# A change to a kernel

A Trainium2 kernel in raw Bass. Each change is traced through the code before it is run; then its result is given, and at the end why.

## The inputs

The reference program's inputs, by name, type and shape:

~~~text
x: float32 [3125, 256]
src: int32 [100000]
dst: int32 [100000]
edge_attr_128: float32 [100000, 128]
edge_weight: float32 [100000]
edge_weight_n2: float32 [100000]
L0_gnn_W1: float32 [256, 256]
L0_gnn_W2: float32 [256, 256]
L1_gnn_Wn: float32 [256, 256]
L1_gnn_bn: float32 [256]
L1_gnn_We: float32 [256, 128]
L1_gnn_be: float32 [256]
L1_gnn_attn: float32 [1, 1, 256]
L2_gnn_gamma: float32 [256]
L2_gnn_beta: float32 [256]
L2_gnn_W_in: float32 [256, 256]
L2_gnn_b_in: float32 [256]
L2_gnn_W_out: float32 [256, 256]
L2_gnn_b_out: float32 [256]
L2_gnn_W_x2i: float32 [512, 512]
L2_gnn_b_x2i: float32 [512]
L2_gnn_W_h2h: float32 [256, 512]
L3_gnn_W_conv: float32 [256, 128]
L3_gnn_b_conv: float32 [128]
L3_gnn_W_lin: float32 [128, 64]
L3_gnn_b_lin: float32 [64]
L3_gnn_W_dec1: float32 [64, 128]
L3_gnn_b_dec1: float32 [128]
L3_gnn_W_dec2: float32 [128, 256]
L3_gnn_b_dec2: float32 [256]
~~~

## The kernel

This version passes the check below. Parts that the changes do not touch are left out, as marked.

~~~python
import concourse.bass as bass
from concourse import mybir
from contextlib import ExitStack
fp32 = mybir.dt.float32
bf16 = mybir.dt.bfloat16
i32 = mybir.dt.int32
ALU = mybir.AluOpType
ACT = mybir.ActivationFunctionType
AX = mybir.AxisListType
ds = bass.ds
N = 3125
E = 100000
D = 256
DE = 128
P = 125
NB = N // P
EC = E // P
# ... lines 18 to 29 left out
F = 8
SRC, DST, WIN, WOUT, EDGE = range(5)
# ... lines 32 to 35 left out
class Steps:
    def __init__(self, sems, unroll, amount=1, i0=0, head=0):
        self.sems, self.unroll, self.amount, self.i0, self.head = sems, unroll, amount, i0, head
    def begin(self, eng):
        if self.i0 == 0:
            for sem in self.sems:
                eng.sem_inc(sem, self.head)
    def begin_with_dma(self, pool, k):
        if self.i0 == 0:
            for sem in self.sems:
                pool.dma_start(k["spare"][k["spare_rows"]:k["spare_rows"] + 1, :], k["ones"][0:1, :]).then_inc(sem, self.head)
                k["spare_rows"] += 1
    def from_turn(self, i0):
        return Steps(self.sems, self.unroll, self.amount, i0, self.head)
    def sem(self, j):
        return self.sems[j % len(self.sems)]
# ... lines 52 to 54 left out
    def after(self, eng, i, j):
        eng.wait_ge(self.sem(j), (self._count(i, j) + 1) * self.amount + self.head)
    def freed(self, eng, i, j):
        eng.wait_ge(self.sem(j), self._count(i, j) * self.amount + self.head)
class Chain:
    def __init__(self, eng, sem, start=0):
        self.eng, self.sem, self.start, self.n = eng, sem, start, 0
# ... lines 62 to 65 left out
class Scope:
# ... lines 67 to 70 left out
    def sb(self, name, shape, dt=fp32):
        return self.ctx.enter_context(self.nc.sbuf_tensor(f"{self.tag}_{name}", shape, dt))
    def ps(self, name, shape, dt=fp32):
        return self.ctx.enter_context(self.nc.psum_tensor(f"{self.tag}_{name}", shape, dt))
    def sem(self, name):
        self.sems.append(self.ctx.enter_context(self.nc.semaphore(f"{self.tag}_{name}")))
        return self.sems[-1]
# ... lines 78 to 81 left out
    def steps(self, name, slots=2, unroll=5, amount=1, head=0):
        return Steps([self.sem(f"{name}{s}") for s in range(slots)], unroll, amount, head=head)
# ... lines 84 to 89 left out
def phase_order(nc, k, src, dst, w_in, w_out, edge_attr, we, be, attn):
    ctx = ExitStack()
    with ctx:
# ... lines 93 to 95 left out
        pay = s.sb("pay", [P, EC, 4])
# ... lines 97 to 99 left out
        we_sb = s.sb("we_sb", [128, 2, DE])
        bec = s.sb("bec", [128, 2])
        vrow = s.sb("vrow", [P, DE])
        becol = s.sb("becol", [P, 1])
# ... lines 104 to 107 left out
        with ExitStack() as inner:
# ... lines 109 to 139 left out
            with nc.Block() as block:
# ... lines 141 to 185 left out
                def _(dve):
# ... lines 187 to 193 left out
                    for raw, blk, f in ((raws, sblk, SRC), (rawd, dblk, DST)):
# ... lines 195 to 198 left out
                        chain(v.scalar_tensor_tensor(pay[:, :, f], blk[:, :], -float(P), node[:, :], ALU.mult, ALU.add))
# ... lines 200 to 218 left out
                    chain(v.tensor_scalar(turns[:, :], turns[:, :], MAGIC, None, ALU.add))
                    chain(v.tensor_scalar(k["group_start"][0:1, 30:31], turns[:, :], -MAGIC, None, ALU.add))
                    chain(v.tensor_copy(g0[:, :], pK[0:NB, 256:257]))
                    chain(v.tensor_tensor(first[:, :], inc[:, :], nch[:, :], ALU.subtract))
                    chain(v.scalar_tensor_tensor(first[:, :], g0[:, :].to_broadcast([NB, NB]), float(G), first[:, :], ALU.mult, ALU.add))
                    chain(v.tensor_scalar(base[:, :], first[:, :], float(L), None, ALU.mult))
                    for q in range(NB):
                        chain(v.scalar_tensor_tensor(acc[:, :], ioc[:, :], first[:, q:q + 1], acc[:, :], ALU.is_ge, ALU.add))
                    dve.sem_inc(listed, 1)
                    dve.wait_ge(vdone, 1)
                    chain(v.tensor_copy(vrow[:, :], pK[0:P, 384:512]))
                    chain(v.tensor_copy(becol[:, :], pM[0:P, 256:257]))
                    for h in range(4):
                        w = NCA // 4
                        dve.wait_ge(rowed, h + 1)
                        chain(v.tensor_copy(row[:, h * w:(h + 1) * w], pR[0:1, (h % 2) * 512:(h % 2) * 512 + w]))
                        dve.sem_inc(packed, 1)
                    chain(v.tensor_scalar(row[:, :], row[:, :], -1.0, None, ALU.add))
                    chain(v.tensor_scalar(rq[:, :], row[:, :], -float(NB // 2), 1.0 / NB, ALU.add, ALU.mult))
                    chain(v.tensor_scalar(rq[:, :], rq[:, :], MAGIC, None, ALU.add))
                    chain(v.tensor_scalar(rq[:, :], rq[:, :], -MAGIC, None, ALU.add))
                    chain(v.scalar_tensor_tensor(row[:, :], rq[:, :], -float(NB), row[:, :], ALU.mult, ALU.add))
                    chain(v.tensor_scalar(k["tile_at"][:, :], row[:, :], float(TS), None, ALU.mult))
                    chain(v.tensor_scalar(k["parts_at"][SRC][:, :], row[:, :], 3.0, None, ALU.mult))
                    chain(v.tensor_scalar(k["parts_at"][DST][:, :], rq[:, :], 3.0, None, ALU.mult))
                @block.scalar
                def _(act):
                    act.wait_ge(loaded, 7 * 16)
                    nc.scalar.copy(pay[:, :, WIN], win[:, :])
                    nc.scalar.copy(pay[:, :, WOUT], wout[:, :])
                    for t in range(2):
                        act.wait_ge(turned, t + 1)
                        nc.scalar.copy(keyt[:, t, :, :], pT[0:100, 8 * t:8 * t + 8, 0:P]).then_inc(copied, 1)
                @block.tensor
                def _(pe):
                    t_ = nc.tensor
                    pe.wait_ge(spread, 1)
                    for t in range(2):
                        t_.matmul(pK[0:P, 384:512], attnb[:, t, :], we_sb[:, t, :], start=(t == 0), stop=(t == 1))
                    for t in range(2):
                        ins = t_.matmul(pM[0:P, 256:257], attnb[:, t, :], bec[:, t:t + 1], start=(t == 0), stop=(t == 1))
                    ins.then_inc(vdone, 1)
                    pe.wait_ge(keyed, 1)
                    for t, what in enumerate((key, dblk)):
                        for q in range(8):
                            ins = t_.transpose(pT[0:100, 8 * t + q, 0:P], what[:, 100 * q:100 * q + 100], k["ident"][0:P, 0:P])
                        ins.then_inc(turned, 1)
                    pe.wait_ge(hot, 2)
                    t_.matmul(pM[0:4 * NB, 0:4 * NB], k["zeros_bf"][0:P, 0:4 * NB], k["zeros_bf"][0:P, 0:4 * NB],
                              start=True, stop=False, skip_group_check=True)
                    with pe.Fori(0, EC // 8) as i:
                        for j in range(2):
                            c = 8 * i + 4 * j
                            t_.matmul(pM[0:4 * NB, 0:4 * NB], ohd[:, ds(c, 4), :].rearrange("p a b -> p (a b)"),
                                      ohs[:, ds(c, 4), :].rearrange("p a b -> p (a b)"),
                                      start=False, stop=False, skip_group_check=True)
                    t_.matmul(pM[0:4 * NB, 0:4 * NB], k["zeros_bf"][0:P, 0:4 * NB], k["zeros_bf"][0:P, 0:4 * NB],
                              start=False, stop=True, skip_group_check=True).then_inc(counted, 1)
                    pe.wait_ge(m4ed, 1)
                    for j in range(4):
                        ins = t_.matmul(pK[0:NB, 0:NB], k["ident"][0:4 * NB, NB * j:NB * j + NB],
                                        m4[:, NB * j:NB * j + NB], start=(j == 0), stop=(j == 3))
                    ins.then_inc(summed, 1)
                    pe.wait_ge(grouped, 1)
                    t_.matmul(pK[0:1, 128:128 + NB + 1], grp[:, :], ptri[:, 0:NB + 1], start=True, stop=True)
                    t_.matmul(pK[0:NB, 256:257], ptri[:, 0:NB], grp[:, :], start=True, stop=True).then_inc(prefixed, 1)
                    pe.wait_ge(listed, 1)
                    for h in range(4):
                        w = NCA // 4
                        if h >= 2:
                            pe.wait_ge(packed, h - 1)
                        t_.matmul(pR[0:1, (h % 2) * 512:(h % 2) * 512 + w], k["ones"][0:NB, 0:1],
                                  acc[:, h * w:(h + 1) * w], start=True, stop=True).then_inc(rowed, 1)
            clear_semaphores(nc, a)
        with ExitStack() as inner:
            b = Scope(nc, inner, "put")
            C = k["columns"]
            rows = b.sb("rows", [P, 2, C * P])
            drow = b.sb("drow", [NB, 2, C * P])
            ohdT = b.sb("ohdT", [NB, 2, C * P])
# ... lines 299 to 305 stand in the diff
            col = b.sb("col", [P, 2, C])
            pos = b.sb("pos", [P, 2, C])
            chk = b.sb("chk", [P, 2, C])
            index = b.sb("index", [P, 2, C], i32)
            stage = [b.sb(f"stage{h}", [P, C, F]) for h in range(2)]
            pK = b.ps("pK", [128, 512])
            pL = b.ps("pL", [128, 2, 512])
            loaded = b.steps("loaded", 2, 2, 16)
            hot = b.steps("hot", 2, 2, head=1)
# ... lines 315 to 326 stand in the diff
                    keys_v = k["key_rows"].rearrange("(g c) p -> g (c p)", c=C)
                    dblk_v = k["dblk_rows"].rearrange("(g c) p -> g (c p)", c=C)
                    ea_v = edge_attr.rearrange("(p c) k -> p c k", p=P)
                    with sp.Fori(0, EC // C // 2) as i:
                        for h in range(2):
                            ranked.freed(sp, i, h)
                            hot.freed(sp, i, h)
                            g = 2 * i + h
                            sp.dma_start(rows[:, h, :], keys_v[ds(g, 1), :].to_broadcast([P, C * P])).then_inc(loaded.sem(h), 16)
                            sp.dma_start(drow[:, h, :], dblk_v[ds(g, 1), :].to_broadcast([NB, C * P])).then_inc(loaded.sem(h), 16)
                            sp.dma_start(ea[:, h, :, :], ea_v[:, ds(g * C, C), :]).then_inc(loaded.sem(h), 16)
                @block.vector
                def _(dve):
                    v = nc.vector
                    for h in range(2):
                        v.memset(stage[h][:, :, :], 0.0).then_inc(cleared, 1)
                    dve.wait_ge(cleared, 2)
                    for step in (hot, ranked, placed):
                        step.begin(dve)
                    with dve.Fori(0, EC // C // 2) as i:
                        for h in range(2):
                            g = 2 * i + h
                            chain = Chain(dve, dve_chain, g * PER)
                            dve.wait_ge(loaded.sem(h), 48 * i + 48)
                            looked.freed(dve, i, h)
                            v.tensor_scalar(ohdT[:, h, :], drow[:, h, :], iop[0:NB, :], None, ALU.is_equal)
                            v.tensor_tensor(ohd[:, h, :, :], dblk[:, ds(g * C, C)].unsqueeze(2).to_broadcast([P, C, NB]),
                                            io25[:, :].unsqueeze(1).to_broadcast([P, C, NB]), ALU.is_equal)
                            chain(v.tensor_tensor(ohs[:, h, :, :], sblk[:, ds(g * C, C)].unsqueeze(2).to_broadcast([P, C, NB]),
                                                  io25[:, :].unsqueeze(1).to_broadcast([P, C, NB]), ALU.is_equal))
                            dve.sem_inc(hot.sem(h), 1)
                            for j in range(C):
# ... lines 359 to 369 stand in the diff
                            chain(v.tensor_reduce(pos[:, h, :], hit[:, h, :, :], AX.X, ALU.add))
                            chain(v.tensor_tensor(pos[:, h, :], pos[:, h, :], rank[:, h, :], ALU.add))
                            chain(v.tensor_scalar(chk[:, h, :], pos[:, h, :], -(L - 1) / 2.0, 1.0 / L, ALU.add, ALU.mult))
                            chain(v.tensor_scalar(chk[:, h, :], chk[:, h, :], MAGIC, None, ALU.add))
                            chain(v.tensor_scalar(chk[:, h, :], chk[:, h, :], -MAGIC, None, ALU.add))
                            chain(v.scalar_tensor_tensor(pos[:, h, :], chk[:, h, :], -float(L), pos[:, h, :], ALU.mult, ALU.add))
                            chain(v.scalar_tensor_tensor(index[:, h, :], pos[:, h, :], float(NCA), chk[:, h, :], ALU.mult, ALU.add))
                            assert chain.n == PER, chain.n
                            dve.sem_inc(placed.sem(h), 1)
# ... lines 379 to 384 stand in the diff
                            looked.freed(act, i, h)
                            for j in range(C):
# ... lines 387 to 393 stand in the diff
                    looked.begin(pe)
                    t_.matmul(pK[0:NB, 0:NB], k["ident"][0:NB, 0:NB], base[:, :], start=True, stop=False,
                              skip_group_check=True).then_inc(counted, 1)
                    with pe.Fori(0, EC // C // 2) as i:
                        for h in range(2):
                            g = 2 * i + h
                            hot.after(pe, i, h)
                            placed.freed(pe, i, h)
                            for j in range(C):
                                pe.wait_ge(copied, g * C + j + 1)
                                t_.matmul(pK[0:NB, 0:NB], ohd[:, h, j, :], ohs[:, h, j, :], start=False, stop=False,
                                          skip_group_check=True).then_inc(counted, 1)
                                ins = t_.matmul(pL[0:P, h, NB * j:NB * j + NB], ohdT[:, h, j * P:(j + 1) * P], pre[:, h, j, :],
                                                start=True, stop=True)
                            ins.then_inc(looked.sem(h), 1)
                @block.gpsimd
                def _(pool):
                    sent.begin_with_dma(pool, k)
                    with pool.Fori(0, EC // C // 2) as i:
                        for h in range(2):
                            placed.after(pool, i, h)
                            staged.after(pool, i, h)
                            pool.sem_inc(passed, 1)
                            for j in range(C):
                                nc.gpsimd.indirect_dma_start(
                                    slots, bass.IndirectOffsetOnAxis(index[:, h, j:j + 1], 0),
                                    stage[h][:, j, :], None).then_inc(sent.sem(h), 16)
                    for h in range(2):
                        sent.freed(pool, EC // C // 2, h)
            clear_semaphores(nc, b)
class Norm:
    CHAINED = 5
    def __init__(self, s):
        self.stats, self.mv = s.sb("stats", [P, 2, 6]), s.sb("mv", [P, 2, 2])
        self.ve, self.sd, self.rs = s.sb("ve", [P, 2]), s.sb("sd", [P, 2]), s.sb("rs", [P, 2])
        self.shifted = s.steps("shifted")
        self.rooted = s.steps("rooted")
        self.passed = s.sem("passed")
    def on_dve(self, nc, dve, chain, i, j, r, y):
        h, v = j % 2, nc.vector
        chain(v.bn_stats(self.stats[:, h, :], r))
        dve.sem_inc(self.passed, 1)
        chain(v.bn_aggr(self.mv[:, h, :], self.stats[:, h, :]))
        chain(v.tensor_scalar(self.ve[:, h:h + 1], self.mv[:, h, 1:2], EPS, None, ALU.add))
        dve.sem_inc(self.shifted.sem(j), 1)
        self.rooted.after(dve, i, j)
        chain(v.reciprocal(self.rs[:, h:h + 1], self.sd[:, h:h + 1]))
        chain(v.tensor_scalar(y, r, self.mv[:, h, 0:1], self.rs[:, h:h + 1], ALU.subtract, ALU.mult))
    def on_act(self, nc, act, i, j):
        h = j % 2
        self.shifted.after(act, i, j)
        nc.scalar.activation(self.sd[:, h:h + 1], self.ve[:, h:h + 1], ACT.Sqrt).then_inc(self.rooted.sem(j), 1)
def load_rows(sp, rows, sem):
    for tile, vector in rows:
        sp.dma_start(tile[:, :], vector.partition_broadcast(P)).then_inc(sem, 16)
def group_range(eng, k, d):
    g0 = eng.value_load(k["group_start"][0:1, ds(d, 1)], min_val=0, max_val=NG - 1)
    g1 = eng.value_load(k["group_start"][0:1, ds(d + 1, 1)], min_val=1, max_val=NG)
    return g0, g1
def tiles_of(ps):
    return ps[0:P, 0:NB * TS].rearrange("p (s q) -> p s q", q=TS)
def word(k, c, f):
    return k["edges"][:, ds(c, 1), f:f + 1].rearrange("p a b -> p (a b)")
def turns_of(eng, k):
    return eng.value_load(k["group_start"][0:1, 30:31], min_val=1, max_val=NT)
class Offsets:
    def __init__(self, eng, s, name, table, most):
        self.eng, self.table, self.most = eng, table, most
        self.regs = s.registers(eng, name)
    def load(self, g):
        self.eng.load(self.regs, self.table[0:1, ds(G * g, G)])
    def some(self, a, b):
        return [self.eng.snap(r, min_val=0, max_val=self.most) for r in self.regs[a:b]]
def zero_tiles(nc, k, ps, a=0, b=7):
    for q in range(a, b):
        nc.tensor.matmul(ps[:, 512 * q:512 * q + 512], k["zeros_bf"][:, 0:128], k["zeros_bf"][:, :], start=True, stop=False,
                         skip_group_check=True)
class Ring:
    def __init__(self, s, parts):
        self.parts = parts
# ... lines 474 to 503 left out
def phase_adjacency(nc, k):
    ctx = ExitStack()
    with ctx:
# ... lines 507 to 518 left out
        with nc.Block() as block:
# ... lines 520 to 554 left out
            def _(act):
                for sem in stored:
                    act.sem_inc(sem, 16)
                with act.Fori(0, NB // 5) as i:
                    for j in range(5):
# ... lines 560 to 564 left out
                        for a, b in ((0, 16), (16, NB)):
                            nc.scalar.copy(T[:, j % 2, a:b, :], tiles_of(ps)[:, a:b, 0:P]).then_inc(moved, 1)
# ... lines 567 to 622 left out
def phase_lookup(nc, k, tag, part, values, per_turn, finish, prepare=None):
    ctx = ExitStack()
    with ctx:
# ... lines 626 to 636 left out
        looked = s.steps("looked", 2, 2, head=1)
        finished = s.steps("finished", 2, 2, head=1)
        ended = s.sem("ended")
        with nc.Block() as block:
# ... lines 641 to 644 left out
            def _(pe):
# ... lines 646 to 671 left out
                looked.begin(pe)
# ... lines 673 to 679 left out
            def _(act):
                with act.Fori(0, turns_of(act, k)) as i:
                    for j in range(RING):
# ... lines 683 to 686 left out
                        else:
                            looked.after(act, i, 0)
                        nc.scalar.copy(turned[:, j % 2, :], pt[0:P, j % 2, :]).then_inc(copied, 1)
            @block.vector
            def _(dve):
# ... lines 692 to 702 left out
                finished.begin(dve)
                n = chain.n
                with dve.Fori(0, turns_of(dve, k)) as i:
                    for h in range(2):
                        g = RING * i + 2 * h
                        chain = Chain(dve, chain_sem, n + (2 * i + h) * per_turn)
                        looked.after(dve, i, h)
                        chain(v.tensor_reduce(z[:, h, :], pz[0:L, h, 0:6 * G].rearrange("p (c t) -> p c t", t=3), AX.X, ALU.add))
# ... lines 711 to 714 left out
def phase_greatest(nc, k, logit, negated):
    ctx = ExitStack()
    with ctx:
# ... lines 718 to 729 left out
        with nc.Block() as block:
# ... lines 731 to 734 left out
            def _(dve):
# ... lines 736 to 743 left out
                with dve.Fori(0, NB) as d:
# ... lines 745 to 757 left out
                    v.tensor_reduce(tops[:, ds(d, 1), :].rearrange("p a n -> p (a n)"),
                                    top(d).rearrange("p (c n) -> p n c", n=P), AX.X, ALU.max).then_inc(joined, 1)
                dve.sem_inc(read, RING)
                dve.wait_ge(turned, 1)
                v.tensor_reduce(greatest[:, :], ps[0:P, 0:NB * L].rearrange("p (b l) -> p b l", l=L), AX.X, ALU.max).then_inc(ended, 1)
# ... lines 763 to 770 left out
            def _(act):
                def lower(d):
                    nc.scalar.copy(top(d), floor[:, :]).then_inc(lowered, 1)
# ... lines 774 to 795 left out
def phase_weighted(nc, k, tag, by_dst, table, width, weight, make, attention=None):
    ctx = ExitStack()
    with ctx:
# ... lines 799 to 806 left out
        left_ready, right_ready, used = (s.steps(n, PARTS, PARTS, head=1) for n in ("left", "right", "used"))
# ... lines 808 to 810 left out
        multiplied, added = (None, None) if by_dst else (s.steps("multiplied", 2, pairs), s.steps("added", 2, pairs))
# ... lines 812 to 814 left out
        if attention:
            logit, negated = attention
            far, power = s.sb("far", [L, 2, G * P], bf16), s.sb("power", [L, PARTS, W, P])
            measured, powered = s.sem("measured"), s.steps("powered", PARTS, PARTS, head=1)
# ... lines 819 to 834 left out
        with nc.Block() as block:
# ... lines 836 to 840 left out
            def _(pe):
                t_ = nc.tensor
                def multiply(d, h, after_last):
# ... lines 844 to 852 left out
                    for r in range(pairs):
                        if r == 1:
                            pe.wait_ge(last_moved, after_last)
                        if not isinstance(d, int) or d + r // 2 > 0:
                            added.freed(pe, d, r)
# ... lines 858 to 861 left out
                def step(d, h, n):
# ... lines 863 to 865 left out
                    if n == 2 and not by_dst:
                        added.freed(pe, d - 1, 1)
                    zero_tiles(nc, k, ps)
                    with pe.Fori(g0, g1) as g:
                        at.load(g)
                        for f in range(PARTS):
                            if W * f % 4 == 0:
                                four = at.some(W * f, W * f + 4)
                            left_ready.after(pe, g, f)
                            right_ready.after(pe, g, f)
# ... lines 876 to 883 left out
                used.begin(pe)
# ... lines 885 to 887 left out
            def _(act):
                def widen(g):
                    r = act.snap(g % RING, min_val=0, max_val=RING - 1)
                    act.wait_ge(ring.arrived, g + 1)
                    for f in range(PARTS):
                        used.freed(act, g, f)
                        nc.scalar.copy(left[:, f, :, :].rearrange("p c n -> p (c n)"), ring.slot(r, lf, W * f, W * f + W)
                                       ).then_inc(left_ready.sem(f), 1)
                        if attention:
                            powered.after(act, g, f)
                            nc.scalar.activation(right[:, f, :, :], power[:, f, :, :], ACT.Exp).then_inc(right_ready.sem(f), 1)
                def take(d):
                    act.wait_ge(summed, d + 1)
                    nc.scalar.copy(hooks["rows"](act, d), product(0)).then_inc(read, 1)
                def step(d, h, n):
# ... lines 903 to 910 left out
                    nc.scalar.copy(T[h][:, 0:half, :], tiles_of(ps)[:, 0:half, 0:P]).then_inc(moved, 1)
                    if n == 2 and by_dst:
                        hooks["act"](act, d - 2)
                left_ready.begin(act)
                if attention:
                    right_ready.begin(act)
# ... lines 917 to 923 left out
            def _(dve):
                v = nc.vector
                def add(d):
                    for r in range(pairs):
                        out = hooks["sum"][:, 2 * r:min(2 * r + 2, NB), :].rearrange("p b n -> p (b n)")
                        multiplied.after(dve, d, r)
                        v.tensor_tensor(out, out, product(r, out.shape[-1]), ALU.add).then_inc(added.sem(r), 1)
# ... lines 931 to 955 left out
                def step(d, h, n):
# ... lines 957 to 968 left out
                    if n > 0:
                        if n == 2:
                            for f in range(2):
                                added.freed(dve, d - 1, f)
                        add(d - 1)
                hooks["start"](dve)
                if attention:
                    powered.begin(dve)
                    dve.sem_inc(measured, 1)
                    measure(0)
                else:
                    right_ready.begin(dve)
# ... lines 981 to 985 left out
                else:
                    for f in range(2):
                        added.freed(dve, NB - 1, f)
# ... lines 989 to 994 left out
def phase_attended(nc, k, x1, x2, attention):
    PER = 9
    def make(s):
# ... lines 998 to 1014 left out
        def dve(dve, d):
            v = nc.vector
            den, stats, mv, ve, sd, rs, r, y = (b[n][:, :] for n in ("den", "stats", "mv", "ve", "sd", "rs", "r", "y"))
            chain = Chain(dve, chain_sem, d * PER)
# ... lines 1019 to 1034 left out
            assert chain.n == PER, chain.n
# ... lines 1036 to 1066 left out
def phase_gemm(nc, k, tag, src, kc, weights, width, out, out_width, rows, chained, epilogue, prepare=None):
# ... lines 1068 to 1070 left out
    st = {n: steps.from_turn(i0) for n, steps in k["gemm_steps"].items()}
    with ctx:
# ... lines 1073 to 1082 left out
        with nc.Block() as block:
# ... lines 1084 to 1093 left out
            def _(pool):
                st["stored"].begin_with_dma(pool, k)
                with pool.Fori(0, 5) as i:
                    for j in range(5):
                        st["finished"].after(pool, i, j)
# ... lines 1099 to 1102 left out
            def _(act):
                st["copied"].begin(act)
                with act.Fori(0, 5) as i:
                    for j in range(5):
                        st["turned"].after(act, i, j)
                        st["multiplied"].freed(act, i, j)
                        nc.scalar.copy(xt[:, j % 2, :, :], pt[:, j % 2, 0:kc * 128].rearrange("p (t q) -> p t q", q=128)[:, :, 0:P]
                                       ).then_inc(st["copied"].sem(j), 1)
            @block.tensor
            def _(pe):
                t_ = nc.tensor
                def turn(i, j):
                    st["loaded"].after(pe, i, j)
# ... lines 1116 to 1119 left out
                def multiply(i, j):
                    st["copied"].after(pe, i, j)
# ... lines 1122 to 1126 left out
                for n in ("turned", "multiplied"):
                    st[n].begin(pe)
# ... lines 1129 to 1135 left out
            def _(dve):
                dve.wait_ge(ready, n_ready)
                st["finished"].begin(dve)
                if prepare:
                    prepare(dve, y, prepared)
                with dve.Fori(0, 5) as i:
                    for j in range(5):
                        b = 5 * i + j
                        chain = Chain(dve, chain_sem, b * chained)
                        st["multiplied"].after(dve, i, j)
# ... lines 1146 to 1150 left out
def phase_apply(nc, k, tag, table, width, out, rows, chained, epilogue, resid=None, norm=False):
# ... lines 1152 to 1154 left out
    st = {n: steps.from_turn(i0) for n, steps in k["apply_steps"].items()}
    with ctx:
# ... lines 1157 to 1159 left out
        X = s.sb("X", [P, NB, D]) if resid is not None else None
# ... lines 1161 to 1167 left out
        with nc.Block() as block:
            @block.sync
            def _(sp):
                sp.dma_start(H[:, :, :], table.rearrange("b p n -> p b n")).then_inc(ready, 16)
                if resid is not None:
                    sp.dma_start(X[:, :, :], resid.rearrange("b p n -> p b n")).then_inc(ready, 16)
# ... lines 1174 to 1180 left out
            def _(pool):
                st["stored"].begin_with_dma(pool, k)
                with pool.Fori(0, 5) as i:
                    for j in range(5):
                        st["finished"].after(pool, i, j)
# ... lines 1186 to 1189 left out
            def _(pe):
                pe.wait_ge(ready, n_ready)
                st["summed"].begin(pe)
                with pe.Fori(0, 5) as i:
                    for j in range(5):
                        st["loaded"].after(pe, i, j)
# ... lines 1196 to 1207 left out
            def _(dve):
                dve.wait_ge(ready, n_ready)
                st["finished"].begin(dve)
                with dve.Fori(0, 5) as i:
                    for j in range(5):
                        b = 5 * i + j
                        chain = Chain(dve, chain_sem, b * chained)
                        st["summed"].after(dve, i, j)
# ... lines 1216 to 1219 left out
                        epilogue(dve, chain, i, j, b, t, y[:, j % 2, :], tiles, at(X) if X is not None else None, nm)
# ... lines 1221 to 1223 left out
def phase_attention(nc, k, x1, x2):
    with ExitStack() as ctx:
# ... lines 1226 to 1229 left out
        def to_logits(dve, chain, z, g):
            c = G * g
            chain(v.tensor_tensor(z, z, k["edges"][:, ds(c, 2 * G), EDGE], ALU.add))
# ... lines 1233 to 1238 left out
def phase_batch_norm(nc, k, x2, gamma, beta):
    ctx = ExitStack()
    with ctx:
        s = Scope(nc, ctx, "bn")
        X, Q = s.sb("X", [P, NB, D]), s.sb("Q", [P, NB, D])
# ... lines 1244 to 1248 left out
        with nc.Block() as block:
            @block.sync
            def _(sp):
                sp.dma_start(X[:, :, :], x2.rearrange("b p n -> p b n")).then_inc(loaded, 16)
# ... lines 1253 to 1257 left out
            def _(pe):
                pe.wait_ge(loaded, 48)
                for q in range(NB):
                    ins = nc.tensor.matmul(pm[:, :], k["ones"][0:P, :], X[:, q, :], start=(q == 0), stop=(q == NB - 1))
# ... lines 1262 to 1267 left out
            def _(act):
                act.wait_ge(centred, 1)
                nc.scalar.activation(Q[:, :, :], X[:, :, :], ACT.Square).then_inc(squared, 1)
# ... lines 1271 to 1273 left out
            def _(dve):
# ... lines 1275 to 1280 left out
                v.tensor_tensor(X[:, :, :], X[:, :, :], wide(mean), ALU.subtract).then_inc(centred, 1)
# ... lines 1282 to 1286 left out
                chain(v.tensor_tensor(Q[:, :, :], X[:, :, :], wide(scale), ALU.mult))
                v.tensor_tensor(Q[:, :, :], Q[:, :, :], wide(bt), ALU.add).then_inc(done, 1)
        clear_semaphores(nc, s)
def phase_gates(nc, k, x2, w_x2i, b_x2i, w_h2h, x3):
    ctx = ExitStack()
    KC = 3 * D // 128
    with ctx:
# ... lines 1294 to 1297 left out
        X, Hn = s.sb("X", [P, NB, D]), s.sb("Hn", [P, NB, D])
        bias = s.sb("bias", [P, 2 * D])
# ... lines 1300 to 1308 left out
        biased, gated = s.steps("biased"), s.steps("gated", head=1)
        PER = 5 + Norm.CHAINED
        with nc.Block() as block:
            @block.sync
            def _(sp):
                sp.dma_start(w[:, 0:4, :], w_x2i.rearrange("(t c) n -> c t n", c=128)).then_inc(ready, 16)
                sp.dma_start(w[:, 4:6, :], w_h2h.rearrange("(t c) n -> c t n", c=128)).then_inc(ready, 16)
                load_rows(sp, [(bias, b_x2i)], ready)
                sp.dma_start(X[:, :, :], x2.rearrange("b p n -> p b n")).then_inc(ready, 16)
# ... lines 1318 to 1323 left out
            def _(pool):
                with pool.Fori(0, 5) as i:
                    for j in range(5):
                        finished.after(pool, i, j)
# ... lines 1328 to 1331 left out
            def _(pe):
                t_ = nc.tensor
                def turn(i, j):
                    loaded.after(pe, i, j)
# ... lines 1336 to 1340 left out
                with pe.Fori(0, 5) as i:
                    turn(i, 0)
                    for j in range(5):
                        if j < 4:
                            turn(i, j + 1)
                        copied.after(pe, i, j)
# ... lines 1347 to 1351 left out
            def _(act):
                def copy(i, j):
                    turned.after(act, i, j)
                    multiplied.freed(act, i, j)
                    nc.scalar.copy(xt[:, j % 2, :, :], pt[:, j % 2, 0:KC * 128].rearrange("p (t q) -> p t q", q=128)[:, :, 0:P]
                                   ).then_inc(copied.sem(j), 1)
                gated.begin(act)
                with act.Fori(0, 5) as i:
                    copy(i, 0)
                    for j in range(5):
                        if j < 4:
                            copy(i, j + 1)
                        biased.after(act, i, j)
# ... lines 1365 to 1369 left out
            def _(dve):
                v = nc.vector
                dve.wait_ge(ready, 80)
                with dve.Fori(0, 5) as i:
                    for j in range(5):
                        b, h = 5 * i + j, j % 2
                        chain = Chain(dve, chain_sem, b * PER)
                        at = (lambda A: A[:, ds(b, 1), :].rearrange("p a n -> p (a n)"))
                        multiplied.after(dve, i, j)
                        gated.freed(dve, i, j)
                        chain(v.tensor_tensor(pre[:, h, :], po[0:P, h, :], bias[:, :], ALU.add))
                        dve.sem_inc(biased.sem(j), 1)
                        gated.after(dve, i, j)
# ... lines 1383 to 1386 left out
                        chain(v.tensor_tensor(r[:, h, :], r[:, h, :], at(X), ALU.add))
                        stored.freed(dve, i, j)
                        nm.on_dve(nc, dve, chain, i, j, r[:, h, :], y[:, h, :])
                        assert chain.n == PER
                        dve.sem_inc(finished.sem(j), 1)
        clear_semaphores(nc, s)
def phase_decoder(nc, k, h3, w_lin, b_lin, w_dec1, b_dec1, w_dec2, b_dec2, x3, out):
    ctx = ExitStack()
    HID0, HID1 = w_lin.shape
    with ctx:
# ... lines 1397 to 1401 left out
        X = s.sb("X", [P, NB, D])
# ... lines 1403 to 1410 left out
        lined, z_ready, decoded, d_ready = (s.steps(n, head=1) for n in ("lined", "z_ready", "decoded", "d_ready"))
        PER = 2 + Norm.CHAINED
        with nc.Block() as block:
            @block.sync
            def _(sp):
# ... lines 1416 to 1421 left out
                sp.dma_start(X[:, :, :], x3.rearrange("b p n -> p b n")).then_inc(ready, 16)
# ... lines 1423 to 1427 left out
            def _(pool):
                with pool.Fori(0, 5) as i:
                    for j in range(5):
                        finished.after(pool, i, j)
# ... lines 1432 to 1435 left out
            def _(pe):
                t_ = nc.tensor
                def turn(i, j):
                    loaded.after(pe, i, j)
# ... lines 1440 to 1442 left out
                lined.begin(pe)
                decoded.begin(pe)
                with pe.Fori(0, 5) as i:
                    turn(i, 0)
                    for j in range(5):
# ... lines 1448 to 1450 left out
                        copied.after(pe, i, j)
                        z_ready.freed(pe, i, j)
                        t_.matmul(pz[0:HID1, h, 0:P], wl[:, :], ht[:, h, :], start=True, stop=True).then_inc(lined.sem(j), 1)
                        z_ready.after(pe, i, j)
                        d_ready.freed(pe, i, j)
                        t_.matmul(pd[0:HID0, h, 0:P], w1[:, :], zt[:, h, :], start=True, stop=True).then_inc(decoded.sem(j), 1)
                        d_ready.after(pe, i, j)
# ... lines 1458 to 1460 left out
            def _(act):
                act.wait_ge(ready, 16 * 7)
                z_ready.begin(act)
                d_ready.begin(act)
                with act.Fori(0, 5) as i:
                    for j in range(5):
                        h = j % 2
                        turned.after(act, i, j)
                        lined.freed(act, i, j)
                        nc.scalar.copy(ht[:, h, :], pt[:, h, 0:P]).then_inc(copied.sem(j), 1)
                        lined.after(act, i, j)
                        decoded.freed(act, i, j)
                        nc.scalar.activation(zt[:, h, :], pz[0:HID1, h, 0:P], ACT.Identity, bias=bl[:, :]).then_inc(z_ready.sem(j), 1)
                        decoded.after(act, i, j)
                        multiplied.freed(act, i, j)
                        nc.scalar.activation(dt[:, h, :], pd[0:HID0, h, 0:P], ACT.Relu, bias=b1[:, :]).then_inc(d_ready.sem(j), 1)
                        nm.on_act(nc, act, i, j)
            @block.vector
            def _(dve):
                v = nc.vector
                dve.wait_ge(ready, 16 * 7)
                with dve.Fori(0, 5) as i:
                    for j in range(5):
                        b, h = 5 * i + j, j % 2
                        chain = Chain(dve, chain_sem, b * PER)
                        multiplied.after(dve, i, j)
                        chain(v.tensor_tensor(r[:, h, :], po[0:P, h, 0:D], b2[:, :], ALU.add))
                        chain(v.tensor_tensor(r[:, h, :], r[:, h, :], X[:, ds(b, 1), :].rearrange("p a n -> p (a n)"), ALU.add))
                        stored.freed(dve, i, j)
                        nm.on_dve(nc, dve, chain, i, j, r[:, h, :], y[:, h, :])
                        assert chain.n == PER
                        dve.sem_inc(finished.sem(j), 1)
        clear_semaphores(nc, s)
def build_program(nc, a, out):
    ctx = ExitStack()
    with ctx:
# ... lines 1497 to 1499 left out
        k = {
# ... lines 1501 to 1509 left out
            "columns": 8, "spare": dram("spare", [8, P]), "spare_rows": 0, "sent": s.steps("sent", 2, 2, 16 * 8, head=16), "gemm_turn": 0, "apply_turn": 0,
        }
        k["gemm_steps"] = {n: s.steps(f"gemm_{n}", amount=16 if n in ("loaded", "stored") else 1,
                                           head={"loaded": 0, "stored": 16}.get(n, 1))
                           for n in ("loaded", "turned", "copied", "multiplied", "finished", "stored")}
        k["apply_steps"] = {n: s.steps(f"apply_{n}", amount=16 if n in ("loaded", "stored") else 1,
                                           head={"loaded": 0, "stored": 16}.get(n, 1))
# ... lines 1517 to 1521 left out
        t4, h3 = dram("t4", [NB, P, DE]), dram("h3", [NB, P, DE])
# ... lines 1523 to 1525 left out
        with ExitStack() as inner:
# ... lines 1527 to 1541 left out
            def with_logit(dve, chain, b, po, y, tiles):
                chain(v.tensor_tensor(y[:, 0:D], po[:, 0:D], tiles["bn"][:, :], ALU.add))
                chain(v.scalar_tensor_tensor(po[:, 0:D], y[:, 0:D], 1.0, tiles["attn"][:, :], ALU.mult, ALU.mult,
                                             accum_out=k["hs"][:, ds(b, 1)]))
# ... lines 1546 to 1565 left out
        phase_gemm(nc, k, "wc", x3, 2, [(a["L3_gnn_W_conv"], 0, DE)], DE, t4, DE, {}, 1, scaled(DE))
        phase_apply(nc, k, "c3", t4, DE, h3, {"bc": a["L3_gnn_b_conv"]}, 3, relued)
# ... lines 1568 to 1591 left out
~~~

## The check

Each version is built for the chip and then run in the instruction-level simulator with its race detector on. The run must end, and the outputs must be finite and agree with the reference within bounds. A version can fail by a data race, a semaphore race, a deadlock, NaN or inf, wrong values, a read of memory that it has not written, or a refusal by the build. The simulator fills memory that was never written with NaN and refuses most reads of bytes that still belong to an earlier tile.

## Change 1, to the kernel above

~~~diff
--- before.py
+++ after.py
@@ -299,7 +299,7 @@
             ohd, ohs = b.sb("ohd", [P, 2, C, NB], bf16), b.sb("ohs", [P, 2, C, NB], bf16)
             ea = b.sb("ea", [P, 2, C, DE])
             prod = b.sb("prod", [P, 2, C, DE])
-            junk = b.sb("junk", [P, C, P], bf16)
+            junk, copy = b.sb("junk", [P, C, P], bf16), b.sb("copy", [P, C, DE], bf16)
             pre = b.sb("pre", [NB, 2, C, NB])
             rank = b.sb("rank", [P, 2, C])
             hit = b.sb("hit", [P, 2, C, NB])
@@ -315,12 +315,13 @@
             ranked = b.steps("ranked", 2, 2, head=1)
             looked = b.steps("looked", 2, 2, head=1)
             placed = b.steps("placed", 2, 2, head=1)
-            staged = b.steps("staged", 2, 2)
+            staged = b.steps("staged", 2, 2, head=1)
             sent = k["sent"]
             counted, copied, cleared = b.sem("counted"), b.sem("copied"), b.sem("cleared")
             dve_chain, passed = b.sem("dve_chain"), b.sem("passed")
             slots = k["slots"].rearrange("l c f -> (l c) f")
-            PER = 13
+            added = b.sem("added")
+            PER = 11
             with nc.Block() as block:
                 @block.sync
                 def _(sp):
@@ -359,11 +360,9 @@
                                 ins = v.scalar_tensor_tensor(junk[:, j, :], rows[:, h, j * P:(j + 1) * P], key[:, ds(g * C + j, 1)],
                                                              tri[:, :], ALU.is_equal, ALU.mult, accum_out=rank[:, h, j:j + 1])
                                 chain(ins) if j == C - 1 else None
+                            staged.freed(dve, i, h)
                             chain(v.tensor_tensor(prod[:, h, :, :], ea[:, h, :, :], vrow[:, :].unsqueeze(1).to_broadcast([P, C, DE]), ALU.mult))
-                            chain(v.tensor_reduce(col[:, h, :], prod[:, h, :, :], AX.X, ALU.add))
                             dve.sem_inc(ranked.sem(h), 1)
-                            sent.freed(dve, i, h)
-                            chain(v.tensor_scalar(stage[h][:, :, EDGE], col[:, h, :], becol[:, :], None, ALU.add))
                             looked.after(dve, i, h)
                             chain(v.tensor_tensor(hit[:, h, :, :], pL[0:P, h, 0:C * NB].rearrange("p (c s) -> p c s", s=NB),
                                                   ohs[:, h, :, :], ALU.mult))
@@ -379,6 +378,7 @@
                 @block.scalar
                 def _(act):
                     act.wait_ge(cleared, 2)
+                    staged.begin(act)
                     with act.Fori(0, EC // C // 2) as i:
                         for h in range(2):
                             g = 2 * i + h
@@ -387,7 +387,14 @@
                                 act.wait_ge(counted, g * C + j + 1)
                                 nc.scalar.copy(pre[:, h, j, :], pK[0:NB, 0:NB]).then_inc(copied, 1)
                             sent.freed(act, i, h)
-                            nc.scalar.copy(stage[h][:, :, 0:4], pay[:, ds(g * C, C), :]).then_inc(staged.sem(h), 1)
+                            nc.scalar.copy(stage[h][:, :, 0:4], pay[:, ds(g * C, C), :])
+                            ranked.after(act, i, h)
+                            for j in range(C):
+                                ins = nc.scalar.activation(copy[:, j, :], prod[:, h, j, :], ACT.Copy, accum_out=col[:, h, j:j + 1])
+                            ins.then_inc(added, 1)
+                            act.wait_ge(added, g + 1)
+                            nc.scalar.activation(stage[h][:, :, EDGE], col[:, h, :], ACT.Identity, bias=becol[:, :]
+                                                 ).then_inc(staged.sem(h), 1)
                 @block.tensor
                 def _(pe):
                     t_ = nc.tensor
~~~

### Trace

1. Hunks in order.
 - Tiles: a new SBUF tile `copy` [P, C, DE] in bf16, 8*128*2 = 2048 bytes per partition.
 - Semaphores: `staged` gains `head=1`, `added` is new, and `PER` falls from 13 to 11.
 - Vector body: gains `staged.freed(dve, i, h)` before the `prod` product. It loses the `tensor_reduce` into `col`, the wait `sent.freed(dve, i, h)` and the write of `stage[h][:, :, EDGE]`.
 - Scalar start: `staged.begin(act)`.
 - Scalar body: the copy into `stage[h][:, :, 0:4]` loses its increment. It is followed by `ranked.after`, eight Copy activations with `accum_out=col[:, h, j:j + 1]`, an increment and wait on `added`, and an Identity activation into `stage[h][:, :, EDGE]` that increments `staged.sem(h)`.

2. The count of `PER`. Chained Vector instructions per g are now: `ohs`, the last `junk`, `prod`, `hit`, the reduce into `pos`, the add of `rank`, three on `chk`, `pos` and `index`. That is 11, so the assert holds. The loop has EC = 100000 / 125 = 800 columns, hence 100 groups; i runs 0 to 49.

3. Operands of the new instructions. The Copy activation reads fp32 SBUF, writes bf16 SBUF, and accumulates into fp32 `col`; the Trainium skill's page on activation tables says the accumulator sums the fp32 results, so the bf16 `copy` does not narrow the sum. Identity with a [P, 1] bias has the form the decoder uses with `bl`. `becol` is written in the earlier block by `chain(v.tensor_copy(becol[:, :], pM[0:P, 256:257]))`, under that name. Both are SBUF operands that the Scalar engine can read and write.

4. Does `col` hold its sums when Identity reads it? The eighth activation carries `ins.then_inc(added, 1)`, and `act.wait_ge(added, g + 1)` follows: 1 at g=0, 51 at g=50, 100 at g=99. The Scalar queue is strict FIFO by the skill's PSUM page, and one increment per g keeps the count exact. Each `copy` slice is rewritten only after that wait of the previous group, and nothing reads it.

5. Is `prod[h]` safe? The semaphore values, taking the left-out `_count` as i for two slots and unroll 2, are as follows. At i=0 `staged.freed` waits for 1, supplied by `staged.begin(act)`. At i=1 it waits for 2, reached when Identity of the same h at i=0 completes, after the `added` wait has covered the reads of `prod`. At i=49 it waits for 50. In the other direction `ranked.after(act, i, h)` waits for i+2, and `dve.sem_inc(ranked.sem(h), 1)` stands behind the chained product. Both directions close.

6. Can the new waits form a cycle? At g=0 the Vector engine passes `staged.freed` on the head, increments `ranked`, then waits at `looked.after`. That needs PE, which needs the Scalar copies into `pre`; the Scalar engine issues those before `ranked.after`. At g=2 the Vector engine needs Identity of g=0, which needs `ranked` of g=0, already given. `sent.freed(act, ...)` at g=2 needs the pool DMAs of g=0, which need `placed` and `staged` of g=0. Every edge points backward in g or earlier in the same group, so no cycle appears.

7. Does `stage[h]` stay protected? Both writers of columns 0 to 4 are now on the Scalar engine, and both stand after `sent.freed(act, i, h)`. At i=1 that is 1*128 + 16 = 144, meaning all eight DMAs of g=0 are done. The copy without an increment precedes Identity on the same FIFO queue, and `staged.after(pool, i, h)` waits for Identity. Columns 5 to 7 come from the memsets behind `cleared`. The stage buffer is covered.

8. What else did the removed `sent.freed(dve, i, h)` hold back? The pool reads two buffers: `stage[h][:, j, :]` and `bass.IndirectOffsetOnAxis(index[:, h, j:j + 1], 0)`. `index[:, h, :]` is written by the Vector engine's last chained instruction, later in the group than the removed line. In the old version the write at g=2 followed a wait for 144 on `sent.sem(0)`, hence the end of g=0's DMAs.

9. Does any remaining path order the `index[:, 0, :]` write at g=2 after the pool's reads at g=0? The Vector waits before it are:
 - `loaded.sem(0)` at 96: SP waited on `ranked` and `hot`, both from the Vector engine.
 - `looked.freed`: PE and g=0 only.
 - `staged.freed` at 2: Identity of g=0, which the pool itself waits for, so it comes before the reads.
 - `looked.after` at i=1: PE at g=2, which waits for `hot`, `placed.freed` (Vector, g=0) and `copied` up to 24.

 The Scalar engine gives those `copied` increments in its loop over j, and `sent.freed(act, 1, 0)` stands after that loop. Before it, at g=1, the Scalar engine waited on `sent.sem(1)` at only the head value 16. None reaches the DMAs of g=0.

10. The same for a middle trip: at g=50 (i=25, h=0) the Scalar engine's earlier waits cover the DMAs up to g=47, from its wait at g=49. The pool reads of g=48 are not among them, and the Vector engine overwrites that slot. At g=99 the unordered reads are those of g=97. `passed` is incremented by the pool, but no printed line here waits on it. The write and the reads of one SBUF tile are therefore unordered from g=2 on.

11. A related question is `placed.sem(0)`: the pool waits for 2 at g=0, and the Vector increment to 3 at g=2 is no longer ordered after that wait either. That increment comes after the `index` write in program order, so the memory conflict comes first.

12. Weighing. The `prod`, `col`, `stage` and `staged` handshakes close. The slot of `index` lost its only guard with the removed Vector wait, and the gap does not depend on timing, since no chain of waits exists on any schedule. The loosened `placed` count is second. The forecast is a race report on `index`, between the Vector write at g=2 and the pool's indirect DMA offsets of g=0.

Verdict before the run: it fails with a data race (chance of passing: 5 in 100).

### Result

The version failed with a data race.

~~~text
RaceCondition: Single-core race (core 0)
WRITE(put_index) without proper synchronization with prior op READ(put_index) that updates all_sent0 to 32, but this WRITE only waited on all_sent0 >= 16.
Prior Instruction I-944 :  PL DMACopy out=[dt.float32@slots_set:[[8, 208896], [1, 8]]] in=[dt.float32@put_stage0_set:[[64, 125], [1, 8]], dt.int32@put_index_set:[[16, 125], [1, 1]], R[Pool_last_index_942]] queue=qPoolDynamic mode=Copy oob_is_err=True cce_op=AluOpType.bypass single_packet=False ant_dge_precooked=False  update:S[all_sent0]+=16
Current Instruction I-563 : DVE TensorScalarPtr wait:S[put_dve_chain]>=R[DVE_tmp_560] out=[dt.int32@put_index_set:[[16, 125], [1, 8]]] in=[dt.float32@put_pos_set:[[16, 125], [1, 8]], 1632, dt.float32@put_chk_set:[[16, 125], [1, 8]]] op0=AluOpType.mult reverse0=False op1=AluOpType.add reverse1=False apply_transpose=False is_tensor_scalar_addr=False is_scalar_tensor_tensor=True is_tensor_tensor_scan=False negate_second_output=False  update:S[put_dve_chain]++1
~~~

## Trying a fix

Step 9 found it: the Vector write of `put_index` at g=2 had only `all_sent0` >= 16, while g=0's DMA read raises it to 32. Removing `sent.freed(dve, i, h)` caused it. Restored directly before `index`, that wait demands 144 and also orders the `placed` increment.

~~~diff
--- before.py
+++ after.py
@@ -373,4 +373,5 @@
                             chain(v.tensor_scalar(chk[:, h, :], chk[:, h, :], -MAGIC, None, ALU.add))
                             chain(v.scalar_tensor_tensor(pos[:, h, :], chk[:, h, :], -float(L), pos[:, h, :], ALU.mult, ALU.add))
+                            sent.freed(dve, i, h)
                             chain(v.scalar_tensor_tensor(index[:, h, :], pos[:, h, :], float(NCA), chk[:, h, :], ALU.mult, ALU.add))
                             assert chain.n == PER, chain.n
~~~

At g=2 the Vector engine waits for all eight DMAs of g=0 before rewriting `index[:, 0, :]`; those need only `placed` and `staged` of g=0, so no cycle arises. `PER` stays 11, since a wait is not chained. The next `placed` increment now follows the pool's earlier wait. What remains is a fault hidden behind the first, perhaps in the Scalar accumulation into `col`; its handshakes appear closed, so passing is likely. Chance of passing: 88 in 100.

The patched version passed the check.

The run confirms that the race on `index` is gone and that the check found nothing behind it; the patched version was not run on a chip. The 144 rests on the left-out `_count` being i. "also orders the `placed` increment" holds, but that order was not needed. The patch cures the fault and keeps the sum and the `EDGE` write on the Scalar engine; the overlap that it forbids, of the `index` rewrite with the DMAs of two groups earlier, was the fault itself.

## Why change 1 failed

A compute engine's rewrite of a slot that another engine's DMAs read must be ordered, by its own wait or by a chain of earlier ones, after those reads are done; the code shows the reader and the message the short count. Before the change `sent.freed(dve, i, h)` at the `EDGE` write stood earlier on the Vector queue and so covered `index` too.

A chip would be exposed too: the Trainium skill's architecture overview calls unsynchronised concurrent access a real hazard, and changed offsets could send rows to wrong slots (not run).

The trace in hindsight. The forecast was right. Steps 8 and 9 decided it, and their numbers hold: 96 on `loaded.sem(0)`, 24 on `copied`, 144 on `sent.sem(0)`. Step 5 takes the left-out `_count` as i, which the printed 16 fits at i=0 only; the 32 is the head plus the 16 of the first DMA and does not test `_count`.

Step 11, which step 12 ranks second, sees a loosened count where there is no fault. The `placed` increment to 3 is indeed not ordered after the pool's wait for 2, but it follows the two increments that this wait counts, on the same Vector queue. An increment that a wait for at least a count leaves out is safe when it is ordered after those it counts. In the patched version it is ordered after the wait as well.

To carry over. When a wait leaves an engine's queue, as here with the write that moved, list the later accesses on that queue that it protected, here the write of the DMA offset tile, and check that another order covers each.
